# A change to a kernel

A Trainium2 kernel in raw Bass. Each change is traced through the code before it is run; then its result is given, and at the end why.

## The inputs

The reference program's inputs, by name, type and shape:

~~~text
x: float32 [8, 256, 1024]
condB_codebook: float32 [8]
itok_B_2_6: int32 [8]
L0_cond_weight: float32 [1024, 1024]
L0_cond_scale_log: float32 [1024, 8, 1]
L0_cond_lora_A: float32 [64, 1024]
L0_cond_lora_B: float32 [1024, 64]
L1_cond_W_gate: float32 [2752, 1024]
L1_cond_W_up: float32 [2752, 1024]
L1_cond_W_down: float32 [1024, 2752]
L1_cond_A_gate: float32 [1, 16, 16, 1024]
L1_cond_B_gate: float32 [1, 16, 2752, 16]
L1_cond_A_up: float32 [1, 16, 16, 1024]
L1_cond_B_up: float32 [1, 16, 2752, 16]
L1_cond_A_down: float32 [1, 16, 16, 2752]
L1_cond_B_down: float32 [1, 16, 1024, 16]
~~~

## The kernel

This version passes the check below. Parts that the changes do not touch are left out, as marked.

~~~python
import concourse.bass as bass
from concourse import mybir
from contextlib import ExitStack
import numpy as np
def cond_resid_kernel(
    nc: bass.Bass,
    x: bass.AP,
    codebook: bass.AP,
    adapter: bass.AP,
    weight: bass.AP,
    scale_log: bass.AP,
    lora_A: bass.AP,
# ... lines 13 to 23 left out
):
# ... lines 25 to 30 left out
    P = 128
    NB, SEQ, D = x.shape
    TOK = NB * SEQ
    KD = D // P
    CH = 512
    NC = TOK // CH
# ... lines 37 to 39 left out
    NJ = -(-F1 // P)
    FH = F1 - (NJ - 1) * P
    NR = A_gate.shape[1]
    R = A_gate.shape[2]
    BR = NB * R
    CB = CH // SEQ
    CR = CB * R
    RL = lora_A.shape[0]
    LEVELS = codebook.shape[0]
    NT = LEVELS - 1
    GR = scale_log.shape[1]
    HALF = CH
    SCALE0 = 32.0 / 64.0
    SCALE1 = 0.5
    Q = 32
    NI = P // Q
    DI = D // NI
# ... lines 57 to 75 left out
    def sem(name, stack):
        return stack.enter_context(nc.semaphore(name))
    with ctx:
        def keep(name, shape, dt):
            return ctx.enter_context(nc.sbuf_tensor(name, shape, dt))
        half_of = keep("half_of", [P, CB], f32)
# ... lines 82 to 84 left out
        st = ctx
        XBYTES = 7 * KD // 2 * CH * 4
# ... lines 87 to 95 left out
        qsum = place("qsum", [P, D], f32, S0 + 16384)
        eff = place("eff", [P, D], f32, S0 + 20480)
        lw = place("lw", [P, D], f32, S0 + 24576)
        la = place("la", [P, D], f32r, S0 + 28672)
# ... lines 100 to 108 left out
        lb = place("lb", [P, 2, RL], f32, S0 + 78336)
        minus = place("minus", [P, P], f32r, S0 + 78848)
        lbT = place("lbT", [P, 2, P], f32r, S0 + 79360)
        scale = place("scale", [P, KD, GR], f32, S0 + 80384)
        rscale = place("rscale", [P, KD, GR], f32, S0 + 80640)
        cb = place("cb", [P, LEVELS], f32, S0 + 80896)
# ... lines 115 to 124 left out
        bankA = pb2("bankA")
        bank7 = pb("bank7")
        bank5 = pb("bank5")
        bankC = pb2("bankC")
# ... lines 129 to 143 left out
        s_cb = sem("s_cb", st)
        s_la = sem("s_la", st)
        s_ophi = sem("s_ophi", st)
        s_lalo = sem("s_lalo", st)
        s_lb0 = sem("s_lb0", st)
# ... lines 149 to 171 left out
        s_main = sem("s_main", st)
# ... lines 173 to 184 left out
        TURN = {oc: i for i, oc in enumerate(ORDER)}
        LAST0, LAST1 = TURN[KD - 1, 0], TURN[KD - 1, 1]
# ... lines 187 to 190 left out
        NIT = NC // 2 * NJ
# ... lines 192 to 196 left out
        def wait(eng, s, n):
            if n > 0:
                eng.wait_ge(s, n)
        def rows_of(j):
            return P if j < NJ - 1 else FH
        def jof(it):
# ... lines 203 to 212 stand in the diff
        XORD = R11, T2, R21, T3, T1, T4, R22 = (0, 4, 2, 3, 1, 5, 6)
        xl_at, xh_at, ev_at = base, base + XBYTES, base + 2 * XBYTES
# ... lines 215 to 218 left out
        ev = place("ev", [P, 2, 4, CH], f32, 2 * XBYTES)
# ... lines 220 to 230 left out
        bs = place("bs", [P, 2, 2, 2 * P], f32r, S0 + 44032)
# ... lines 232 to 237 left out
        s2a = place("s2a", [P, CH], f32, S0 + 69120)
        ts = place("ts", [P, 2, 2, CH], f32r, S0 + 71168)
# ... lines 240 to 246 stand in the diff
        B11, B12, B21, B22 = range(4)
        dt_ = aux("dt", [P, 4, CH], f32, 2)
        araw = aux("araw", [P, 4, DI], f32, 2)
        atr = aux("atr", [P, 4, DI], f32, 4)
        OUT = (bank1[:, :], bankA[:, 1, :], bankA[:, 0, :], bank7[:, :], bank5[:, :], bankC[:, 1, :], bankC[:, 0, :])
        PORD = (M7, M5, M6, M1, M2, M4, M3)
# ... lines 253 to 273 left out
        ADAPT = {M2: (0, 0), M3: (0, 1), M7: (1, 1), M4: (1, None)}
# ... lines 275 to 332 left out
        s_ev = sem("p1_ev", st)
# ... lines 334 to 340 left out
        s_z = sem("p1_z", st)
# ... lines 342 to 348 left out
        s_bs = [sem(f"p1_bs{i}", st) for i in range(2)]
        s_an = sem("p1_an", st)
# ... lines 351 to 357 stand in the diff
        s_mk = sem("p1_mk", st)
        s_fl = sem("p1_fl", st)
        s_lad = sem("p1_lad", st)
        s_xtl = sem("p1_xtl", st)
        s_xsum = sem("p1_xsum", st)
# ... lines 363 to 367 left out
        s_raw = [sem(f"p1_raw{i}", st) for i in range(3)]
        s_dst = [sem(f"p1_dst{i}", st) for i in range(4)]
# ... lines 370 to 384 left out
        with nc.Block() as block:
            @block.sync
            def _(sp):
# ... lines 388 to 417 left out
                def store_wa():
# ... lines 419 to 421 left out
                    for m in range(2):
                        for n in range(4):
                            half, kh = ((0, 0), (1, 0), (1, 1), (0, 1))[n]
# ... lines 425 to 437 left out
                def load_an(it):
                    h, j = it // NJ, jof(it)
                    wait(sp, s_ar, it)
                    for half in range(2):
                        for i in range(NI):
                            i_ = min(i, rows_of(j) // Q - 1)
                            sp.dma_start(an[i * Q:(i + 1) * Q, half, :, :],
                                         Ad_d[2 * h * CR:2 * (h + 1) * CR, f_at(half, j) + i_ * Q:f_at(half, j) + (i_ + 1) * Q]
                                         .rearrange("(t c) r -> c t r", t=2)).then_inc(s_an, 16)
                def store_bs(it, g):
# ... lines 448 to 459 stand in the diff
                def load_x(q):
                    s = XORD[q]
# ... lines 462 to 464 left out
                    if s in (R11, R21):
                        src = XR_d[2, (0 if s == R11 else KH):(KH if s == R11 else KD), :, :]
# ... lines 467 to 502 left out
                def store_s(it, n):
                    h, j = it // NJ, jof(it)
                    rows = rows_of(j)
                    sp.wait_ge(s_as, 4 * it + n + 1)
                    sp.dma_start(LT_d[(M5, M6, M3, M7)[n], h, j, 0:rows, :],
                                 (s1a[:, :], s2a[:, :], s2a[:, :], ev[:, 1, 1, :])[n][0:rows, :]).then_inc(s_sst[n], 16)
# ... lines 509 to 544 left out
                def load_rb(pi, h, signal):
                    t, half = ADAPT[PORD[pi]]
# ... lines 547 to 555 left out
                    sp.dma_start(opl[FH:P, R_AT[NJ - 1], :].bitcast(f32), src).then_inc(signal, 16)
# ... lines 557 to 561 left out
                def load_lb(o):
                    for i in range(NI):
                        rows = lora_B[i * DI + o * Q:i * DI + (o + 1) * Q, None, :]
                        sp.dma_start(lb[i * Q:(i + 1) * Q, :, :], rows.to_broadcast([Q, 2, RL])).then_inc(s_lb, 16)
# ... lines 566 to 573 stand in the diff
                    c, kh = m // 2, m % 2
# ... lines 575 to 581 left out
                for i in range(NI):
                    sp.dma_start(scale[i * Q:(i + 1) * Q, 1:KD, :],
                                 scale_log[i * DI + Q:(i + 1) * DI].rearrange("(o r) g u -> r o (g u)", r=Q)).then_inc(s_scr, 16)
# ... lines 585 to 603 left out
                def store_x1(i):
                    o, c = ORDER[i]
                    sp.wait_ge(s_x1t, i + 1)
                    sp.dma_start(XR_d[c, o, :, :], x1t_st[:, i % 2, :]).then_inc(s_x1tst[i % 2], 16)
# ... lines 608 to 612 left out
                for i in range(LAST0):
# ... lines 614 to 628 left out
                    store_x1(i)
# ... lines 630 to 639 stand in the diff
                store_x1(LAST1)
# ... lines 641 to 646 left out
                store_x1(TURN[KD - 2, 2])
                store_x1(TURN[KD - 1, 2])
                store_bs(0, 0)
                store_x1(TURN[KD - 2, 3])
                store_x1(TURN[KD - 1, 3])
# ... lines 652 to 657 stand in the diff
                        sp.wait_ge(s_pd, u)
                        for k in LFIRST.get(u, ()):
                            load_l(k)
                        for k in RFIRST.get(u, ()):
                            load_r(0, k)
                    late_b = it % NJ in (0, 1)
                    if m == 0 and 0 < it < NIT and p == (4 if it % NJ == 1 else 0):
# ... lines 665 to 673 left out
                    if (mm, p) == (7, 1):
# ... lines 675 to 682 stand in the diff
                        if it + 1 < NIT:
# ... lines 684 to 742 left out
            def _(gp):
# ... lines 744 to 761 left out
                def act_sum(it, n):
                    r = slice(0, rows_of(jof(it)))
                    a11, a12, a21, a22 = (ev[r, 1, n_, :] for n_ in range(4))
                    if n == 0:
                        gp.wait_ge(s_av, 3 * it + 3)
                        wait(gp, s_sst[0], 16 * it)
                        ins = tt(s1a[r, :], a12, a22, ALU.add)
                    elif n == 1:
                        gp.wait_ge(s_as, 4 * it + 1)
                        wait(gp, s_sst[2], 16 * it)
                        ins = tt(s2a[r, :], s1a[r, :], a11, ALU.subtract)
                    elif n == 2:
                        gp.wait_ge(s_sst[1], 16 * (it + 1))
                        gp.wait_ge(s_as, 4 * it + 2)
                        ins = tt(s2a[r, :], a21, s2a[r, :], ALU.subtract)
                    else:
                        gp.wait_ge(s_al, 4 * it + 3)
                        ins = tt(a12, a11, a12, ALU.subtract)
# ... lines 780 to 835 left out
                gp.memset(ad[:, :, :, :, :, :].bitcast(f32), 0.0).then_inc(s_z, 1)
                for u in range(END + 7):
                    mm, p, it, m = split(u)
                    if u == 1:
# ... lines 840 to 851 stand in the diff
                        act_sum(it - 1, 0)
# ... lines 853 to 855 left out
                    if 7 * m + p == turn[2] and after:
# ... lines 857 to 874 left out
            def _(act):
                def hi(v):
                    mm, p, it, m = split(v)
                    rows = P
                    s, n = ((s_tr, 1), (s_sum, 2), (s_tr, 4), (s_sum, 3), (s_sum, 1), (s_tr, 3), (s_sum, 4))[p]
                    if s is s_tr:
                        block_ready(act, mm, n)
                    else:
                        act.wait_ge(s, 4 * mm + n)
                    wait(act, s_pd, v - RING + 1)
                    nc.scalar.copy(rh[:, v % RING, 0:KH * rows], wsrc(mm, RSRC[p])).then_inc(s_hi, 1)
                def x_hi(h, q):
                    s = XORD[q]
                    if s in (R11, R21, R22):
                        act.wait_ge(s_x[q], 16 * (h + 1))
# ... lines 890 to 896 stand in the diff
                        ins = nc.scalar.copy(xh[:, s, k:k + 2, :], xr[:, s, k:k + 2, :])
                        ins.then_inc(s_xhi, 1)
                def load_wa(mm):
# ... lines 900 to 905 left out
                    if h == 1:
                        act.wait_ge(s_tlo, 4)
# ... lines 908 to 913 left out
                def b_hi(n):
                    act.wait_ge(s_bt, 2 * n + 2)
                    for g in range(2):
                        wait(act, s_bs[g], 96 * n)
                    w = 2 * rows_of(jof(n))
                    nc.scalar.activation(bh[:, 0:w], bt[:, 0:w], ACT.Copy, scale=SCALE1).then_inc(s_bh, 1)
                def a_hi(n):
                    it, q = n // 4, n % 4
                    r = slice(0, rows_of(jof(it)))
                    act.wait_ge(s_av, 3 * it + (1, 2, 3, 3)[q])
                    wait(act, s_tdm, n)
# ... lines 925 to 937 stand in the diff
                        act.wait_ge(s_dtr, 4 * 5)
                    else:
                        for i in range(4):
                            act.wait_ge(s_dst[i], 16 * NJ)
                    for t in range(2):
                        nc.scalar.copy(td_s[2 * t * CR:(2 * t + 1) * CR, :], bankT[(2 * t + 1) * CR:(2 * t + 2) * CR, :]).then_inc(s_mk, 1)
                def store_raw(it, q):
                    h, j = it // NJ, jof(it)
                    r = slice(0, rows_of(j))
                    act.wait_ge(s_av, 3 * it + q + 1)
                    act.dma_start(LT_d[(M1, M4, M2)[q], h, j, r, :], ev[r, 1, (0, 3, 2)[q], :]).then_inc((s_a11, s_a22, s_a21)[q], 16)
                def act_tail(u, at_):
                    mm, p, it, m = split(u)
# ... lines 951 to 964 stand in the diff
                def load_res(n, part):
                    q, h, t = RES[n]
                    if part == 0:
                        wait(act, s_res, n - 1)
# ... lines 969 to 974 left out
                def rb_hi(pi):
                    act.wait_ge(s_rb, 16 * sum(prod in ADAPT for prod in PORD[:pi + 1]))
                    nc.scalar.copy(oph[FH:P, R_AT[NJ - 1], :], opl[FH:P, R_AT[NJ - 1], :].bitcast(f32)).then_inc(s_rbh, 1)
                def r_hi(pi, k):
                    rows = k_rows(PORD[pi], k)
                    act.wait_ge(s_r[k], r_count(pi, k))
                    nc.scalar.copy(oph[0:rows, R_AT[k], :], opl[0:rows, R_AT[k], :].bitcast(f32)).then_inc(s_rh, 1)
                def l_hi(n):
# ... lines 983 to 991 stand in the diff
                    act.dma_start(nat[0][:, kh, :, :],
                                  x_tok[0:CH, kh * CH:(kh + 1) * CH].rearrange("(t p) d -> p t d", p=P)).then_inc(s_xn[0][kh], 16)
                def lb_hi(o):
                    act.wait_ge(s_trL, o + 1)
                    act.wait_ge(s_delta, o)
                    nc.scalar.copy(lbT[:, 0, :], bankB(o)).then_inc(s_lbhi, 1)
                def nat_hi(u):
                    act.wait_ge(s_trX, u + 1)
                    nc.scalar.copy(lxh[u // KD][:, u % KD, :], bank_of(u)).then_inc(s_hiX, 1)
# ... lines 1001 to 1018 left out
                def bd_copy(o):
                    act.wait_ge(s_trM, o + 1)
                    if o > 0:
                        act.wait_ge(s_bdst, 16 * o)
                    nc.scalar.activation(bd_st[:, :], bankM[:, 0:P], ACT.Copy, scale=SCALE1).then_inc(s_bd, 1)
# ... lines 1024 to 1038 left out
                for i in range(LAST0):
                    for k in range(KD):
# ... lines 1041 to 1045 left out
                        for o in range(1, KD):
# ... lines 1047 to 1050 left out
                            if g == BUILD[o] + LATER[o] and o < KD - 1:
                                if o + 2 < KD:
                                    lb_hi(o + 2)
                                bd_copy(o - 1)
                    out_x1(i)
                bd_copy(KD - 2)
# ... lines 1057 to 1070 stand in the diff
                out_x1(TURN[KD - 2, 3])
                x_hi(0, 2)
                out_x1(TURN[KD - 1, 3])
                x_hi(0, 3)
                for u in range(END):
# ... lines 1076 to 1078 left out
                    if RING <= u + RING - 1 < 7 * NM:
                        hi(u + RING - 1)
                    if u <= 2:
                        x_hi(0, u + 4)
                    if 7 * (NM // 2) - 4 <= u < 7 * (NM // 2) + 3:
                        x_hi(1, u - 7 * (NM // 2) + 4)
                    if p == 5 and mm in (4, 5):
# ... lines 1086 to 1096 stand in the diff
                        act.wait_ge(s_ar, it + 1)
                        wait(act, s_tdm, 4 * it)
                        wait(act, s_z, 1)
                        for t in range(2):
                            ins = nc.scalar.copy(ad[:, :, t, t, 0, :], ar[:, :, t, :])
                        ins.then_inc(s_adh, 1)
                    if live and p == 0:
                        act.wait_ge(s_pd, u + 1)
                        wait(act, s_ev, 4 * (mm - 1) + 1)
                        if m == 0:
                            wait(act, s_ad, it)
                        nc.scalar.copy(tm[:, :], bank1[:, :]).then_inc(s_t, 1)
                    if live and first(it):
# ... lines 1110 to 1117 stand in the diff
                        if live and m == 1 and p == 0:
                            silu(it, 2)
                    if live and m == 1 and p in (3, 5) and not first(it):
                        store_raw(it, p // 2 - 1)
                    for x_ in SPLIT.get(u, ()):
# ... lines 1123 to 1146 left out
            def _(dve):
                dv = nc.vector
                def w_tr(mm, n):
                    half, kh = ((0, 0), (1, 0), (1, 1), (0, 1))[n]
# ... lines 1151 to 1154 left out
                    if n in (0, 2):
                        wait(dve, s_wst[n], 16 * mm)
                    wait(dve, s_sum, 4 * (mm - 1) + (3, 3, 3, 4)[n])
                    wait(dve, s_lo, 7 * (mm - 1) + (1, 4, 6, 7)[n])
                    src = wn[:, half * (rows // Q):(half + 1) * (rows // Q), kh * DI // 2:(kh + 1) * DI // 2].rearrange("p a (k r) -> p k a r", r=Q)
                    dv.transpose(wsrc(mm, n), src).then_inc(s_tr, 1)
                def lo(v):
                    mm, p, it, m = split(v)
                    rows = P
                    dve.wait_ge(s_hi, v + 1)
                    dv.tensor_tensor(rl[:, v % RING, 0:KH * rows], wsrc(mm, RSRC[p]),
                                     rh[:, v % RING, 0:KH * rows].bitcast(f32), ALU.subtract).then_inc(s_lo, 1)
# ... lines 1167 to 1173 stand in the diff
                                         xh[:, s, k:k + 2, :].bitcast(f32), ALU.subtract).then_inc(s_xlo, 1)
                def take(mm, p):
                    it, m = mm // 2, mm % 2
                    r = slice(0, P)
                    e = ev[r, m, :, :]
                    dve.wait_ge(s_pd, 7 * mm + p + 1)
                    if p == 2:
                        dve.wait_ge(s_t, mm + 1)
                        if m == 1:
                            wait(dve, s_a11, 16 * it)
                            wait(dve, s_sst[3], 16 * it)
                        else:
                            wait(dve, s_av, 3 * it)
                        dv.tensor_tensor(e[:, 0:2, :], bankA[r, :, :], tm[r, None, :].to_broadcast([r.stop, 2, CH]),
                                         ALU.add).then_inc(s_ev, 1)
                    if p == 3:
                        if m == 1:
                            wait(dve, s_a21, 16 * it)
                            wait(dve, s_as, 4 * it)
                        dve.wait_ge(s_ev, 4 * mm + 1)
                        dv.tensor_tensor(e[:, 2, :], bank7[r, :], e[:, 1, :], ALU.add).then_inc(s_ev, 1)
                    if p == 4:
                        if m == 1:
                            wait(dve, s_a22, 16 * it)
                        dve.wait_ge(s_ev, 4 * mm + 2)
# ... lines 1199 to 1204 stand in the diff
                    dve.wait_ge(s_bn, 64 * (n + 1))
                    for g in range(2):
                        wait(dve, s_bs[g], 96 * n)
                    w = 2 * rows_of(jof(n))
                    dv.transpose(bt[:, 0:w], bn[:, 0:w // Q, :].rearrange("p a r -> p (a r)")).then_inc(s_bt, 2 if first(n) else 1)
                def b_sub(n):
# ... lines 1211 to 1214 left out
                    dv.tensor_tensor(bt[2 * CR:4 * CR, 0:b], bt[2 * CR:4 * CR, 0:b], bt[2 * CR:4 * CR, b:2 * b],
                                     ALU.subtract).then_inc(s_bt, 1)
                def b_lo(n):
                    dve.wait_ge(s_bh, n + 1)
                    w = 2 * rows_of(jof(n))
                    dv.scalar_tensor_tensor(out=bt[:, 0:w].bitcast(f32r), in0=bt[:, 0:w], scalar=SCALE1,
# ... lines 1221 to 1227 stand in the diff
                        dve.wait_ge(s_x[3], 16)
# ... lines 1229 to 1274 stand in the diff
                    base = 2 * MK * h
                    rows = [slice(i * CR, (i + 1) * CR) for i in range(4)]
                    for t in range(2):
                        mine = rows[2 * t]
                        dve.wait_ge(s_mk, base + 2)
                        dv.tensor_tensor(td_s[mine, :], bankT[mine, :], td_s[mine, :], ALU.add).then_inc(s_mk, 1)
                def make_td(h, t):
                    mine = slice(2 * t * CR, (2 * t + 1) * CR)
                    dve.wait_ge(s_mk, 2 * MK * h + 4)
                    for b in range(CB):
                        part = td_s[mine, b * SEQ:(b + 1) * SEQ]
                        ins = dv.tensor_scalar(part, part, half_of[mine, b:b + 1], None, ALU.mult)
                    ins.then_inc(s_mk, 1)
                def ad_lo(it):
                    dve.wait_ge(s_adh, it + 1)
                    for t in range(2):
                        ins = dv.tensor_tensor(ad[:, :, t, t, 1, :], ar[:, :, t, :], ad[:, :, t, t, 0, :].bitcast(f32),
# ... lines 1292 to 1305 left out
                def dve_tail(u, at_):
                    mm, p, it, m = split(u)
                    for q in range(3):
                        if (7 * m + p) == at_[q] and 0 <= it - 1 < NIT:
                            a_lo(4 * (it - 1) + q + 1)
# ... lines 1311 to 1337 left out
                def evict(r, t, nres):
# ... lines 1339 to 1341 left out
                    for q in TARGETS[PORD[r // 2]]:
                        c = c_tile(q, r % 2, t)
                        if r < 2:
                            ins = dv.tensor_copy(c, BANK2[r % 2][t])
                        else:
                            ins = dv.tensor_tensor(c, BANK2[r % 2][t], c, ALU.add)
                    ins.then_inc(s_ev2, 1)
                nconst = [0]
                def lb_lo(o):
                    if o > 0:
                        dve.wait_ge(s_lbhi, o)
                    dv.tensor_tensor(lbT[:, 1, :], bankB(o), lbT[:, 0, :].bitcast(f32), ALU.subtract).then_inc(s_lblo, 1)
                def settle(ins):
                    nconst[0] += 1
                    ins.then_inc(s_dc, 1)
                    dve.wait_ge(s_dc, nconst[0])
# ... lines 1358 to 1367 stand in the diff
                settle(dv.tensor_scalar_max(thr[:, 1:2], thr[:, 0:1], 1e-8))
                settle(dv.reciprocal(thr[:, 2:3], thr[:, 1:2]))
                settle(dv.tensor_scalar(cbt[:, :], cb[:, :], thr[:, 2:3], None, ALU.mult))
# ... lines 1371 to 1376 stand in the diff
                lb_lo(0)
                def t(i):
# ... lines 1379 to 1469 left out
                    w_tr(0, n)
                lo(0)
# ... lines 1472 to 1489 stand in the diff
                    if RING <= u + RING - 2 < 7 * NM:
                        lo(u + RING - 2)
# ... lines 1492 to 1495 left out
                    if (mm, p) == (6, 3):
                        dve.wait_ge(s_wa, 16 * NI * 4)
# ... lines 1498 to 1501 left out
                    if 0 <= mm < NM and first(it) and p in (4, 6):
                        ts_lo(it // NJ, m, p // 6)
                    if u <= 3:
                        x_lo(0, u + 3)
                    if 7 * (NM // 2) - 3 <= u < 7 * (NM // 2) + 4:
# ... lines 1507 to 1515 stand in the diff
                    if m == 0 and 0 <= it + 1 < NIT:
                        n = it + 1
                        if p == (5 if late_b else 3):
                            b_tr(n)
                        if p == (6 if late_b else 4):
                            b_sub(n)
                        if p == 6 and not late_b:
                            b_lo(n)
                    if m == 1 and 0 <= it < NIT:
                        if p == (4 if it % NJ == 1 else 3):
                            dve.wait_ge(s_an, 128 * (it + 1))
                            dve.wait_ge(s_ev, 4 * mm + 1)
                            dv.transpose(tm[:, 0:P],
                                         an[:, :, :, :].rearrange("p f t r -> p (f t r)")).then_inc(s_ar, 1)
                        if p == 6 and it % NJ != NJ - 1:
# ... lines 1531 to 1543 left out
                    if mm == NM // 2 + 4 and p in (3, 4):
                        make_td(0, p - 3)
# ... lines 1546 to 1570 stand in the diff
                        else:
                            r_lo(0, int(x_[1:]))
# ... lines 1573 to 1604 left out
            def _(pe):
                te = nc.tensor
                OPND = (R11, T2, R21, T3, T1, T4, R22)
                def product(u, signal):
                    mm, p, it, m = split(u)
                    for k in range(KH):
                        cols = slice(k * P, (k + 1) * P)
# ... lines 1612 to 1617 left out
                def ts_ready(h, m, t):
                    pe.wait_ge(s_ts, 4 * h + 2 * m + t + 1)
                    pe.wait_ge(s_tlo, 4 * h + 2 * m + t + 1)
                def lora(u):
                    mm, p, it, m = split(u)
                    h, rows = it // NJ, rows_of(jof(it))
                    half, t = {2: (0, 0), 4: (1, 1), 5: (1, 0), 6: (0, 1)}[p]
                    ts_ready(h, m, t)
# ... lines 1626 to 1641 stand in the diff
                    rows = rows_of(j)
                    half, t = ((0, 0), (1, 1), (0, 1), (1, 0))[q]
# ... lines 1644 to 1646 left out
                    begin, end = first(it) and q == 0, it % NJ == NJ - 1 and q == 3
                    if begin:
                        wait(pe, s_mk, 4 * h)
                    lhs = ad[0:rows, half, t, :, :, :].rearrange("p s h n -> p (s h n)")
                    te.matmul(bankT[:, :], lhs, ah[0:rows, :], start=begin, stop=False)
                    te.matmul(bankT[:, :], lhs, al[0:rows, :], start=False, stop=end).then_inc(s_tdm, 1)
                def td_at(u, at_):
                    mm, p, it, m = split(u)
                    for q in range(4):
                        if 7 * m + p == at_[q] and 0 <= it - 1 < NIT:
                            td(4 * (it - 1) + q)
# ... lines 1658 to 1693 left out
                def nat_minus(u):
                    pe.wait_ge(s_hiX, u + 1)
                    te.matmul(bank_of(u), minus[:, :], lxh[u // KD][:, u % KD, :], start=False, stop=True,
                              skip_group_check=True).then_inc(s_neg, 1)
# ... lines 1698 to 1708 left out
                def ident_add(o):
                    pe.wait_ge(s_dq, QS * o + 2)
                    for i in range(NI):
                        h, at_ = (i * DI + o * Q) // HALF, (i * DI + o * Q) % HALF
                        last = te.matmul(bankD[h][:, at_:at_ + Q], minus2[:, :], minus[:, i * Q:(i + 1) * Q], start=False, stop=True,
                                         skip_group_check=True)
# ... lines 1715 to 1777 left out
                        bd_tr(KD - 1)
# ... lines 1779 to 1793 stand in the diff
                        wait(pe, s_ev, 4 * (mm - 1) + (0, 1, 1, 2, 3, 4, 4)[p])
                    if u == 4:
                        pe.wait_ge(s_x1t, NORD)
                    product(u, first(it) or p in (0, 1, 3))
                    if not first(it) and p in (2, 4, 5, 6):
                        lora(u)
                for n in range(NSTEP):
# ... lines 1801 to 1809 left out
                    for t in range(TT):
# ... lines 1811 to 1818 left out
                        out_ = BANK2[r % 2][t]
# ... lines 1820 to 1846 left out
~~~

## The check

Each version is built for the chip and then run in the instruction-level simulator with its race detector on. The run must end, and the outputs must be finite and agree with the reference within bounds. A version can fail by a data race, a semaphore race, a deadlock, NaN or inf, wrong values, a read of memory that it has not written, or a refusal by the build. The simulator fills memory that was never written with NaN and refuses most reads of bytes that still belong to an earlier tile. The race detector takes semaphore waits and drains, with what follows from them, as order. Queue order serves between TensorE's matmuls and transposes, except in the row-tile case below; on another engine it does not order a compute instruction's write after an earlier compute instruction's read, whatever the distance. It also counts as data races, when nothing orders them, two engines on one PSUM bank and 32-partition quadrant, reads included; two matmuls from different row tiles of one tiling mode into one bank and quadrant; and two Pool instructions in which different Q7 cores both read or both write the same 16 partitions, the cores being counted from each operand's start partition. A wait on an engine's compute instruction covers its earlier compute instructions. Most reads of SBUF or PSUM bytes last written under another tensor's name are refused, padding included.

## Change 1, to the kernel above

~~~diff
--- before.py
+++ after.py
@@ -203,10 +203,8 @@
             return (it - 1) % NJ
         def first(it):
             return it % NJ == 0
-        LATE = ((0, 0, 0), (2, 1, 0), (3, 1, 1), (1, 0, 1))
-        LATE_BANK = ((bankC[0:FH, 1, :], bankC[0:FH, 0, :], bankA[0:FH, 1, :], bankA[0:FH, 0, :]),
-                     (bank7[0:FH, :], bank5[0:FH, :], bankC[0:FH, 1, :], bankC[0:FH, 0, :]))
-        LATE_AT = {8: (0, 0), 9: (0, 1), 11: (0, 2), 12: (0, 3), 14: (1, 0), 15: (1, 1), 16: (1, 2), 17: (1, 3)}
+        RIDE = {8: 0, 14: 1}
+        LATE = {10: 0, 16: 1}
         def f_at(half, j):
             return j * 2 * P + half * rows_of(j)
         s_tdst = sem("s_tdst", ctx)
@@ -240,7 +238,6 @@
         ad = place("ad", [P, 2, 2, 2, 2, Q], f32r, S0 + 79360)
         def aux(name, shape, dt, at):
             return nc.alloc_sbuf_tensor_at(name, shape, dt, offset=aux_at + at * CH * 4)
-        tx = aux("tx", [P, CH], f32, 2)
         td_s = aux("td_s", [P, CH], f32, 0)
         xt = aux("xt", [P, 4, CH // 2], f32, 0)
         dn = aux("dn", [P, D // Q, Q], f32, 0)
@@ -351,7 +348,6 @@
         s_ar = sem("p1_ar", st)
         s_adh = sem("p1_adh", st)
         s_ad = sem("p1_ad", st)
-        s_tc = sem("p1_tc", st)
         s_th = sem("p1_th", st)
         s_tlo = sem("p1_tlo", st)
         s_ts = sem("p1_ts", st)
@@ -448,12 +444,13 @@
                     wait(sp, s_bl, it + 1)
                     wait(sp, s_pd, 7 * (2 * (it - 1) + g + 1))
                     if it % NJ == 1:
-                        sp.wait_ge(s_lad, 8 * (it // NJ) + 4 * (g + 1))
+                        sp.wait_ge(s_fl, 4 * (it // NJ) + 2 * g + 2)
                     for t in range(2):
                         q = 2 * t + g
                         for blk in range(3):
                             src, w = bh[:, :].bitcast(f32) if blk < 2 else bt[:, :], 2 * rows_of(jof(it))
-                            sp.dma_start(bs[blk * CR:(blk + 1) * CR, g, t, 0:w].bitcast(f32),
+                            at_ = (0, CR, 3 * CR)[blk]
+                            sp.dma_start(bs[at_:at_ + CR, g, t, 0:w].bitcast(f32),
                                          src[q * Q:(q + 1) * Q, 0:w]).then_inc(s_bs[g], 16)
                 def load_raw(c, o0, o1, s, signal):
                     sp.dma_start(xr[:, s, 0:o1 - o0, :], XR_d[c, o0:o1, :, :].rearrange("k p n -> p k n")).then_inc(signal, 16)
@@ -566,8 +563,11 @@
                 def load_weight(o):
                     for i in range(NI):
                         sp.dma_start(lw[i * Q:(i + 1) * Q, :], weight[i * DI + o * Q:i * DI + (o + 1) * Q, :]).then_inc(s_lw, 16)
+                sp.dma_start(cb[:, :], codebook.rearrange("(o n) -> o n", o=1).to_broadcast([P, LEVELS])).then_inc(s_cb, 16)
+                for i in range(NI):
+                    sp.dma_start(lb[i * Q:(i + 1) * Q, :, :],
+                                 lora_B[i * DI:i * DI + Q, None, :].to_broadcast([Q, 2, RL])).then_inc(s_lb0, 16)
                 sp.dma_start(qsum[0:RL, :], lora_A).then_inc(s_la, 16)
-                sp.dma_start(cb[:, :], codebook.rearrange("(o n) -> o n", o=1).to_broadcast([P, LEVELS])).then_inc(s_cb, 16)
                 for i in range(NI):
                     sp.dma_start(scale[i * Q:(i + 1) * Q, 0, :], scale_log[i * DI:i * DI + Q].rearrange("r g u -> r (g u)")).then_inc(s_sc, 16)
                 def load_nat(m):
@@ -630,10 +630,11 @@
                 sp.wait_ge(s_gat1, 3 * NB * 16)
                 load_bn(0)
                 load_bd(KD - 1)
-                store_x1(LAST0)
                 stored(sp, KH * NC)
+                sp.wait_ge(s_main, LAST0 + 1)
                 load_raw(0, 0, KH, 0, s_x[0])
                 load_raw(1, 0, KH, 3, s_x[3])
+                store_x1(LAST0)
                 stored(sp, TURN[KD - 2, 0] + 1)
                 load_raw(0, KH, KD - 1, 2, s_x[2])
                 store_bd(KD - 2)
@@ -652,6 +653,8 @@
                 store_bs(0, 1)
                 load_bn(1)
                 load_an(0)
+                def sums_at(it):
+                    return (6, 7, 8, 10) if first(it - 1) else (1, 2, 4, 8) if it == NJ else (1, 2, 4, 6)
                 for u in range(END):
                     mm, p, it, m = split(u)
                     if u in LFIRST or u in RFIRST:
@@ -675,8 +678,8 @@
                         store_wa()
                     if 7 * (NM // 2 - 1) <= u < 7 * (NM // 2):
                         load_x(u - 7 * (NM // 2 - 1))
-                    if 0 <= it - 1 < NIT and 7 * m + p in ((5, 6, 7, 9) if first(it - 1) else (1, 2, 4, 6)):
-                        store_s(it - 1, ((5, 6, 7, 9) if first(it - 1) else (1, 2, 4, 6)).index(7 * m + p))
+                    if 0 <= it - 1 < NIT and 7 * m + p in sums_at(it):
+                        store_s(it - 1, sums_at(it).index(7 * m + p))
                     if m == 1 and p == 4 and it != NJ - 1:
                         if it + 2 < NIT:
                             load_bn(it + 2)
@@ -840,12 +843,12 @@
                         stored(gp, NORD)
                         gp.wait_ge(s_bdst, 16 * KD)
                         gp.wait_ge(s_sum, 4)
-                        gp.memset(ts[3 * CR:P, :, :, :].bitcast(f32), 0.0).then_inc(s_z, 1)
+                        gp.memset(ts[2 * CR:3 * CR, :, :, :].bitcast(f32), 0.0).then_inc(s_z, 1)
                         gp.wait_ge(s_z, 2)
-                        gp.memset(bs[3 * CR:P, :, :, :].bitcast(f32), 0.0).then_inc(s_z, 1)
+                        gp.memset(bs[2 * CR:3 * CR, :, :, :].bitcast(f32), 0.0).then_inc(s_z, 1)
                         gp.wait_ge(s_z, 3)
                     after = 0 <= it - 1 < NIT
-                    turn = (4, 4, 6, 8) if first(it - 1) else (1, 1, 3, 5)
+                    turn = (5, 5, 7, 9) if first(it - 1) else (1, 1, 3, 7) if it == NJ else (1, 1, 3, 5)
                     if p == 0 and 0 <= mm < NM:
                         w_s4(mm)
                     if 7 * m + p == turn[0] and after:
@@ -890,7 +893,7 @@
                         if h == 0 and s != R11:
                             act.wait_ge(s_last, 1 + (s == R22))
                     elif h == 0:
-                        act.wait_ge(s_xsum, {T1: 1, T3: 2, T2: 3, T4: 4}[s])
+                        act.wait_ge(s_xsum, {T1: 1, T2: 2, T4: 3, T3: 4}[s])
                     else:
                         act.wait_ge(s_x[q], 16 + 16 * (s == T3))
                     for k in range(0, KH, 2):
@@ -925,13 +928,15 @@
                     nc.scalar.copy(ah[r, :], ev[r, 1, (0, 3, 1, 2)[q], :]).then_inc(s_ah, 1)
                 def ts_hi(h, m, t):
                     n = 4 * h + 2 * m + t
-                    act.wait_ge(s_tc, n + 1)
+                    act.wait_ge(s_ev, 4 * 2 * NJ * h + 4 * m + (1, 3)[t])
                     if n == 0:
                         act.wait_ge(s_bdst, 16 * KD)
                         stored(act, NORD)
-                    mine = tx[2 * CR:3 * CR, :]
-                    nc.scalar.copy(ts[2 * CR:3 * CR, t, m, :], mine).then_inc(s_th, 1)
-                    nc.scalar.copy(ts[0:CR, t, m, :], mine).then_inc(s_ts, 1)
+                    for rows, signal in ((slice(FH, P), s_th), (slice(0, CR), s_ts)):
+                        for b in range(CB):
+                            cols = slice(b * SEQ, (b + 1) * SEQ)
+                            ins = nc.scalar.activation(ts[rows, t, m, cols], ev[FH:P, m, 3 * t, cols], ACT.Copy, scale=half_of[FH:P, b:b + 1])
+                        ins.then_inc(signal, 1)
                 def td_copy(h):
                     act.wait_ge(s_tdm, 4 * NJ * (h + 1))
                     if h == 0:
@@ -951,14 +956,14 @@
                     if 0 <= it - 1 < NIT:
                         if 7 * m + p in at_:
                             a_hi(4 * (it - 1) + at_.index(7 * m + p) + 1)
-                        if first(it - 1) and m == 0 and p in (3, 4, 5):
-                            store_raw(it - 1, p - 3)
+                        if first(it - 1) and m == 0 and p in (4, 5, 6):
+                            store_raw(it - 1, p - 4)
                         if not first(it - 1) and m == 0 and p == 1:
                             store_raw(it - 1, 2)
                 def silu(it, n):
                     r = slice(0, rows_of(jof(it)))
                     if first(it):
-                        act.wait_ge(s_lad, 8 * (it // NJ) + (1, 3, 4)[n])
+                        act.wait_ge(s_lad, 2 * (it // NJ) + 1)
                     act.wait_ge(s_ev, 4 * 2 * it + (1, 3, 4)[n])
                     q = (slice(0, 1), slice(3, 4), slice(1, 3))[n]
                     nc.scalar.activation(ev[r, 0, q, :], ev[r, 0, q, :], ACT.Silu).then_inc(s_sg, 1)
@@ -983,9 +988,6 @@
                     rows = k_rows(PORD[n // NJ // 2], n % NJ)
                     act.wait_ge(s_l[n % NL], 16 * (n // NL + 1))
                     nc.scalar.copy(oph[0:rows, L_AT[n % NL], :], opl[0:rows, L_AT[n % NL], :].bitcast(f32)).then_inc(s_lh, 1)
-                for i in range(NI):
-                    act.dma_start(lb[i * Q:(i + 1) * Q, :, :],
-                                  lora_B[i * DI:i * DI + Q, None, :].to_broadcast([Q, 2, RL])).then_inc(s_lb0, 16)
                 for i in range(NI):
                     act.dma_start(lw[i * Q:(i + 1) * Q, :], weight[i * DI:i * DI + Q, :]).then_inc(s_lw0, 16)
                 for kh in range(2):
@@ -1057,14 +1059,14 @@
                 hi(0)
                 out_x1(LAST0)
                 hi(1)
+                hi(2)
+                b_hi(0)
                 out_x1(LAST1)
-                x_hi(0, 0)
-                bd_copy(KD - 1)
-                b_hi(0)
-                hi(2)
                 hi(3)
                 hi(4)
                 load_wa(1)
+                x_hi(0, 0)
+                bd_copy(KD - 1)
                 out_x1(TURN[KD - 2, 2])
                 out_x1(TURN[KD - 1, 2])
                 x_hi(0, 1)
@@ -1086,11 +1088,11 @@
                         load_wa(NH + mm - 4)
                     if live and m == 1 and p == 4 and not first(it):
                         a_hi(4 * it)
-                    if 0 <= it - 1 < NIT and first(it - 1) and (m, p) == (0, 2):
+                    if 0 <= it - 1 < NIT and first(it - 1) and (m, p) == (0, 3):
                         a_hi(4 * (it - 1))
                     if (mm, p) == (NM // 2 + 1, 3):
                         td_copy(0)
-                    act_tail(u, (5, 7, 9) if first(it - 1) else (0, 4, 7) if it == NJ else (0, 3, 6))
+                    act_tail(u, (6, 8, 10) if first(it - 1) else (2, 5, 8) if it == NJ else (0, 3, 6))
                     if (m, p) == ((1, 0) if it % NJ in (0, 1) else (0, 5)) and it + 1 < NIT:
                         b_hi(it + 1)
                     if live and m == 1 and p == (5 if it % NJ == 1 else 4):
@@ -1110,8 +1112,8 @@
                         if (m, p) == (1, 6):
                             for n in range(3):
                                 silu(it, n)
-                        if p in (4, 6):
-                            ts_hi(it // NJ, m, p // 6)
+                        if p in (3, 5):
+                            ts_hi(it // NJ, m, p // 5)
                     else:
                         if live and m == 0 and p in (3, 5):
                             silu(it, p // 2 - 1)
@@ -1167,7 +1169,7 @@
                 def x_lo(h, q):
                     s = XORD[q]
                     if h == 0:
-                        dve.wait_ge(s_xsum, {R11: 1, T3: 2, T2: 4, T1: 3, R21: 4, R22: 3, T4: 4}[s])
+                        dve.wait_ge(s_xsum, {R11: 1, T2: 3, R21: 3, T3: 4, T1: 2, T4: 3, R22: 4}[s])
                     for k in range(0, KH, 2):
                         dve.wait_ge(s_xhi, 2 * (7 * h + q) + k // 2 + 1)
                         dv.tensor_tensor(xl[:, s, k:k + 2, :], xr[:, s, k:k + 2, :],
@@ -1199,6 +1201,8 @@
                         dv.tensor_tensor(e[:, 1:4:2, :], bank5[r, None, :].to_broadcast([r.stop, 2, CH]), e[:, 1:3, :],
                                          ALU.add).then_inc(s_ev, 1)
                     if p == 6:
+                        if first(it):
+                            dve.wait_ge(s_fl, 4 * (it // NJ) + 2 * m + 1)
                         dve.wait_ge(s_ev, 4 * mm + 3)
                         dv.tensor_tensor(e[:, 1:3, :], bankC[r, :, :], e[:, 1:3, :], ALU.add).then_inc(s_ev, 1)
                 def b_tr(n):
@@ -1221,7 +1225,7 @@
                                             in1=bh[:, 0:w].bitcast(f32), op0=ALU.mult, op1=ALU.subtract).then_inc(s_bl, 1)
                 def x_sum(n):
                     r = [xr[:, s, :, :] for s in range(7)]
-                    out_, a, b = ((T1, T3, R11), (T3, R22, T3), (T2, R22, T1), (T4, R21, T2))[n]
+                    out_, a, b = ((T1, T3, R11), (T2, R22, T1), (T4, R21, T2), (T3, R22, T3))[n]
                     if n == 0:
                         dve.wait_ge(s_main, LAST0 + 1)
                         dve.wait_ge(s_x[0], 16)
@@ -1229,46 +1233,35 @@
                     if n == 1:
                         dve.wait_ge(s_x[6], 16)
                         dve.wait_ge(s_last, 2)
-                    if n == 3:
+                    if n == 2:
                         dve.wait_ge(s_x[2], 16)
-                        dve.wait_ge(s_xsum, 3)
-                    elif n > 0:
-                        dve.wait_ge(s_xsum, 1)
+                    if n > 0:
+                        dve.wait_ge(s_xsum, min(n, 2))
                     dv.tensor_tensor(r[out_], r[a], r[b], ALU.subtract).then_inc(s_xsum, 1)
                 def a_lo(n):
                     it, q = n // 4, n % 4
                     r = slice(0, rows_of(jof(it)))
                     dve.wait_ge(s_ah, n + 1)
                     dv.tensor_tensor(al[r, :], ev[r, 1, (0, 3, 1, 2)[q], :], ah[r, :].bitcast(f32), ALU.subtract).then_inc(s_al, 1)
-                def ts_mask(h, m, t):
-                    n = 4 * h + 2 * m + t
-                    dve.wait_ge(s_ev, 4 * 2 * NJ * h + 4 * m + (1, 3)[t])
-                    wait(dve, s_tlo, n)
-                    wait(dve, s_ts, n)
-                    if n == 4:
-                        for i in range(4):
-                            dve.wait_ge(s_dst[i], 16 * 5)
-                        for i in range(3):
-                            dve.wait_ge(s_raw[i], 16 * 5)
-                    dv.tensor_tensor(tx[2 * CR:3 * CR, :].rearrange("p (b s) -> p b s", b=CB),
-                                     ev[FH:P, m, 3 * t, :].rearrange("p (b s) -> p b s", b=CB),
-                                     half_of[FH:P, :, None].to_broadcast([CR, CB, SEQ]), ALU.mult).then_inc(s_tc, 1)
                 def ts_lo(h, m, t):
                     dve.wait_ge(s_th, 4 * h + 2 * m + t + 1)
-                    mine = slice(2 * CR, 3 * CR)
-                    dv.tensor_tensor(ts[CR:2 * CR, t, m, :], tx[mine, :], ts[mine, t, m, :].bitcast(f32), ALU.subtract).then_inc(s_tlo, 1)
-                def late_add(h, m, i):
-                    n = 8 * h + 4 * m + i
-                    b = LATE[i][0]
-                    dve.wait_ge(s_fl, n + 1)
+                    for b in range(CB):
+                        cols = slice(b * SEQ, (b + 1) * SEQ)
+                        ins = dv.scalar_tensor_tensor(out=ts[CR:2 * CR, t, m, cols], in0=ev[FH:P, m, 3 * t, cols],
+                                                      scalar=half_of[FH:P, b:b + 1], in1=ts[FH:P, t, m, cols].bitcast(f32),
+                                                      op0=ALU.mult, op1=ALU.subtract)
+                    ins.then_inc(s_tlo, 1)
+                def late_add(h, m):
+                    dve.wait_ge(s_fl, 4 * h + 2 * m + 2)
                     dve.wait_ge(s_ev, 4 * 2 * NJ * h + 4 * (m + 1))
-                    dv.tensor_tensor(ev[0:FH, m, b, :], LATE_BANK[m][i], ev[0:FH, m, b, :], ALU.add).then_inc(s_lad, 1)
+                    e = ev[0:FH, m, 0:4:3, :]
+                    dv.tensor_tensor(e, bankC[0:FH, :, :], e, ALU.add).then_inc(s_lad, 1)
                 def gated(it, n):
                     r = slice(0, rows_of(jof(it)))
                     q = (slice(0, 1), slice(3, 4), slice(1, 3))[n]
                     dve.wait_ge(s_ev, 4 * (2 * it + 1) + (1, 3, 4)[n])
                     if first(it):
-                        dve.wait_ge(s_lad, 8 * (it // NJ) + 4 + (1, 3, 4)[n])
+                        dve.wait_ge(s_lad, 2 * (it // NJ) + 2)
                     dve.wait_ge(s_sg, 3 * it + n + 1)
                     dv.tensor_tensor(ev[r, 1, q, :], ev[r, 1, q, :], ev[r, 0, q, :], ALU.mult).then_inc(s_av, 1)
                 def take_td(h):
@@ -1358,10 +1351,6 @@
                 dve.wait_ge(s_const, 2)
                 settle(dv.tensor_reduce(out=half_of[:, :], in_=msk[:, :].rearrange("p (b j) -> p b j", b=CB),
                                       axis=AX_X, op=ALU.add))
-                dve.wait_ge(s_la, 16)
-                dv.tensor_copy(la[0:RL, :], qsum[0:RL, :]).then_inc(s_ophi, 1)
-                dve.wait_ge(s_ophi, 1)
-                dv.tensor_tensor(la[RL:P, :], qsum[0:RL, :], la[0:RL, :].bitcast(f32), ALU.subtract).then_inc(s_lalo, 1)
                 dve.wait_ge(s_cb, 16)
                 settle(dv.scalar_tensor_tensor(out=cbt[:, :], in0=cb[:, :], scalar=-1.0, in1=cb[:, :], op0=ALU.mult, op1=ALU.max))
                 settle(dv.reduce_max(thr[:, 0:1], cbt[:, :], AX_X))
@@ -1371,6 +1360,10 @@
                 settle(dv.tensor_tensor(step[:, 0:NT], cbt[:, 0:NT], cbt[:, 1:LEVELS], ALU.add))
                 settle(dv.tensor_scalar(thr[:, 0:NT], step[:, 0:NT], 0.5, None, ALU.mult))
                 settle(dv.tensor_tensor(step[:, 0:NT], cbt[:, 1:LEVELS], cbt[:, 0:NT], ALU.subtract))
+                dve.wait_ge(s_la, 16)
+                dv.tensor_copy(la[0:RL, :], qsum[0:RL, :]).then_inc(s_ophi, 1)
+                dve.wait_ge(s_ophi, 1)
+                dv.tensor_tensor(la[RL:P, :], qsum[0:RL, :], la[0:RL, :].bitcast(f32), ALU.subtract).then_inc(s_lalo, 1)
                 dve.wait_ge(s_trL, 1)
                 dv.tensor_copy(lbT[:, 0, :], bankB(0)).then_inc(s_ophi, 1)
                 dve.wait_ge(s_ophi, 2)
@@ -1472,18 +1465,19 @@
                 b_tr(0)
                 b_sub(0)
                 lo(1)
+                lo(2)
                 b_lo(0)
-                lo(2)
                 lo(3)
                 lo(4)
                 x_sum(0)
                 x_lo(0, 0)
-                for n in range(1, 4):
-                    x_sum(n)
+                x_sum(1)
+                x_sum(2)
                 w_tr(1, 0)
                 w_tr(1, 1)
                 x_lo(0, 1)
                 x_lo(0, 2)
+                x_sum(3)
                 for u in range(END):
                     mm, p, it, m = split(u)
                     r = slice(0, rows_of(jof(it)))
@@ -1507,9 +1501,9 @@
                         x_lo(1, u - 7 * (NM // 2) + 3)
                     if m == 1 and p == 5 and 0 <= it < NIT and not first(it):
                         a_lo(4 * it)
-                    if 0 <= it - 1 < NIT and first(it - 1) and (m, p) == (0, 3):
+                    if 0 <= it - 1 < NIT and first(it - 1) and (m, p) == (0, 4):
                         a_lo(4 * (it - 1))
-                    dve_tail(u, (5, 7, 9) if first(it - 1) else (1, 5, 8) if it == NJ else (1, 4, 7))
+                    dve_tail(u, (6, 8, 10) if first(it - 1) else (4, 6, 9) if it == NJ else (1, 4, 7))
                     late_b = it % NJ in (0, 1)
                     if late_b and (m, p) == (1, 1):
                         b_lo(it + 1)
@@ -1546,25 +1540,25 @@
                     if 0 <= mm < NM:
                         second = it % NJ == 1
                         h = it // NJ
-                        if u % (14 * NJ) in LATE_AT:
-                            late_add(h, *LATE_AT[u % (14 * NJ)])
+                        if u % (14 * NJ) in RIDE:
+                            take(mm - 1, 6)
+                        if u % (14 * NJ) in LATE:
+                            late_add(h, LATE[u % (14 * NJ)])
                         if second and m == 0:
-                            if p in (1, 2, 3):
-                                gated(it - 1, p - 1)
+                            if p in (2, 3, 4):
+                                gated(it - 1, p - 2)
                             for n in {3: (2, 3), 4: (4,), 6: (6,)}.get(p, ()):
                                 take(mm, n)
                         elif second:
-                            for n in {3: (2,), 4: (3, 4), 6: (6,)}.get(p, ()):
+                            for n in {4: (2, 3), 5: (4,), 6: (6,)}.get(p, ()):
                                 take(mm, n)
                             if p > 3:
                                 gated(it, p - 4)
                         else:
-                            if p in (2, 3, 4, 6):
+                            if p in (2, 3, 4) or p == 6 and not first(it):
                                 take(mm, p)
                             if m == 1 and p in (2, 4, 6) and not first(it):
                                 gated(it, p // 2 - 1)
-                            if first(it) and p in (3, 5):
-                                ts_mask(h, m, p // 5)
                     for x_ in SPLIT.get(u, ()):
                         if x_[0] == "l":
                             l_lo(int(x_[1:]))
@@ -1626,16 +1620,20 @@
                     pe.wait_ge(s_bs[m], 96 * (it + 1))
                     te.matmul(OUT[p][0:rows, :], bs[:, m, t, half * rows:(half + 1) * rows], ts[:, t, m, :],
                               start=False, stop=True).then_inc(s_pd, 1)
-                def late_lora(h, m, i):
-                    b, half, t = LATE[i]
+                def short_lora(bank, h, m, half, t, begin):
+                    ts_ready(h, m, t)
+                    pe.wait_ge(s_bs[m], 96 * (NJ * h + 1))
+                    return te.matmul(bank, bs[:, m, t, half * FH:(half + 1) * FH], ts[:, t, m, :],
+                                     start=begin, stop=True, skip_group_check=not begin)
+                def ride_lora(h, m):
                     if h == 0 and m == 0:
                         pe.wait_ge(s_z, 3)
-                    ts_ready(h, m, t)
-                    pe.wait_ge(s_bs[m], 96 * (NJ * h + 1))
-                    pe.wait_ge(s_ev, 4 * 2 * NJ * h + ((4, 4, 5, 5), (6, 7, 8, 8))[m][i])
-                    te.matmul(LATE_BANK[m][i],
-                              bs[:, m, t, half * FH:(half + 1) * FH], ts[:, t, m, :],
-                              start=True, stop=True).then_inc(s_fl, 1)
+                    short_lora(OUT[5][0:FH, :], h, m, 1, 0, False)
+                    short_lora(OUT[6][0:FH, :], h, m, 0, 1, False).then_inc(s_fl, 1)
+                def late_lora(h, m):
+                    pe.wait_ge(s_ev, 4 * 2 * NJ * h + 4 * m + 4)
+                    short_lora(bankC[0:FH, 0, :], h, m, 0, 0, True)
+                    short_lora(bankC[0:FH, 1, :], h, m, 1, 1, True).then_inc(s_fl, 1)
                 def td(n):
                     it, q = n // 4, n % 4
                     h, j = it // NJ, jof(it)
@@ -1779,15 +1777,16 @@
                 for u in range(0, 7 * NM):
                     mm, p, it, m = split(u)
                     h = it // NJ
-                    td_at(u, (5, 7, 9, 11) if first(it - 1) else (0, 4, 7, 10) if it == NJ else (0, 3, 6, 9))
-                    if u % (14 * NJ) in LATE_AT:
-                        late_lora(h, *LATE_AT[u % (14 * NJ)])
+                    td_at(u, (6, 8, 10, 12) if first(it - 1) else (2, 5, 8, 11) if it == NJ else (0, 3, 6, 9))
+                    if u % (14 * NJ) in RIDE:
+                        ride_lora(h, RIDE[u % (14 * NJ)])
+                    if u % (14 * NJ) in LATE:
+                        late_lora(h, LATE[u % (14 * NJ)])
                     pe.wait_ge(s_lo, u + 1)
                     if mm in (0, NM // 2):
                         pe.wait_ge(s_xlo, 2 * (7 * h + p + 1))
-                    late = {12: 1, 13: 2, 15: 3, 16: 4, 17: 5, 18: 6, 19: 7, 20: 8}.get(u % (14 * NJ), 0)
-                    if late:
-                        pe.wait_ge(s_lad, 8 * h + late)
+                    if u % (14 * NJ) in (12, 13, 19, 20):
+                        pe.wait_ge(s_lad, 2 * h + u % (14 * NJ) // 7)
                     if p == 0:
                         wait(pe, s_t, mm)
                     else:
~~~

### Trace

**Step 1. Hunks in order.**
- `LATE`, `LATE_BANK`, `LATE_AT` become `RIDE = {8: 0, 14: 1}` and `LATE = {10: 0, 16: 1}`.
- `tx` (aux 2) and `s_tc` go.
- `store_bs`: waits on `s_fl`; third block lands at row `3 * CR`.
- SP preamble: `cb` and the first `lb` load come first; the `lb` load leaves ACT. `store_x1(LAST0)` moves behind two `load_raw` calls that now wait on `s_main`.
- `sums_at` / `turn`: act-sum slots one later; the third also moves at `it == NJ`.
- Pool memsets of `ts`, `bs` cover `2 * CR:3 * CR`.
- `x_hi`, `x_lo`, `x_sum`: new order and counts of `s_xsum`.
- `ts_hi`: masks from `ev` on ACT; `ts_lo` redoes it on DVE; `ts_mask` goes.
- - `act_tail`, `store_raw`, `a_hi`, `a_lo`, `dve_tail`, `td_at` shift; `s_lad` counts 2 per half.
- ACT and DVE preambles reorder `hi`, `b_hi`, `x_hi`, `lo`, `x_sum`, `la`.
- `take` p 6 waits on `s_fl`; `late_add` adds two planes at once.
- DVE loop: `RIDE` take, `gated(it - 1, p - 2)` at p 2, 3, 4, takes of the second pair moved at m = 1.
- PE: `ride_lora`, `late_lora`, waits at u 12, 13, 19, 20.

**Step 2. Shapes.** `half_of[FH:P, :]` was broadcast to `[CR, CB, SEQ]`, so P − FH = CR. Four row blocks of CR transpose into 128 rows, so CR = 32, FH = 96. `first(it)` is it = 0 or NJ, with 96 real rows and adapter rows 96 to 127.

**Step 3. Do the `bs` and `ts` rows still pair?** `at_ = (0, CR, 3 * CR)[blk]` gives b hi at rows 0 and 32, b lo at 96. `ts` holds hi at 0, lo at 32, zero at 64, hi at 96. Products are hi·hi, hi·lo, lo·hi, 0·0. The zero rows precede their first use through `pe.wait_ge(s_z, 3)` in `ride_lora`.

**Step 4. New operands.** In `ts_lo` the inputs `ev[FH:P]`, `ts[FH:P]` and the scalar `half_of[FH:P]` all start at partition 96, so the Trainium skill's "VectorE: DVE Perf Modes" hang over inputs in two quadrants does not arise. `ts[FH:P]` is written under its own name, and `dve.wait_ge(s_th, ...)` covers that. The ACT copies start at 96 and write 96 or 0, with 32 rows. Nothing illegal appears.

**Step 5. Do ride and late corrections reach the right planes?** `OUT[5]` is bankC[1], `OUT[6]` is bankC[0]. Take p 6 adds bankC[0] to plane 1 and bankC[1] to plane 2. Ride puts (half 1, t 0) in `OUT[5]` → plane 2, and (0, 1) in `OUT[6]` → plane 1. These equal the old entries (2,1,0) and (1,0,1). Late puts (0,0) and (1,1) in bankC[0], [1], and `0:4:3` gives planes 0 and 3. The old list agrees. Ride uses `start=False` on columns that the product has just written, so it accumulates by the PSUM page's bit rule.

**Step 6. Counts of `s_fl` and `s_lad`.** Per h, `s_fl` is ride m0 = 1, late m0 = 2, ride m1 = 3, late m1 = 4. Take p 6 waits for 1 and 3, `late_add` for 2 and 4, `store_bs(1, g)` for 2 and 4: all match. `s_lad` reaches 1 and 2, and the PE waits 12//7 = 1, 13//7 = 1, 19//7 = 2, 20//7 = 2 guard the next bankC products.

**Step 7. First trips around the ride.** At u = 8 PE needs `s_tlo` 2, from DVE u = 4 and 6. These need `ts_hi` at ACT u = 3 and 5, which need `s_ev` 1 and 3 from takes at DVE u = 2 and 4. DVE u = 8 runs `take(0, 6)`, needing `s_pd` 7 and `s_fl` 1. PE u = 10 needs `s_ev` 4, which that take gives. For m = 1 the chain is ride at 14, `take(1, 6)` at DVE 14, late and `late_add` at 16. No cycle here.

**Step 8. `x_sum` order.** T1 = T3 − R11, T2 = R22 − T1, T4 = R21 − T2, T3 = R22 − T3. Waits of `min(n, 2)` are 1, 2, 2, so T2 is complete before T4 reads it, and the old T3 is read before being overwritten. DVE issues sums 0 to 2 before `x_lo(0, 1)` and `x_lo(0, 2)`, each of which waits for 3. ACT waits of 1, 2, 3, 4 match the new ordinals.

**Step 9. DVE at the second pair.** Does moving `gated` one slot later meet the takes at m = 0? The code is now:
`if p in (2, 3, 4): gated(it - 1, p - 2)`
`for n in {3: (2, 3), 4: (4,), 6: (6,)}.get(p, ()): take(mm, n)`
The take dictionary is an unchanged context line. Take with p == 2 and m == 0 has `wait(dve, s_av, 3 * it)`.

By hand, it = 1, m = 0, mm = 2:
- u = 16 (p 2): `late_add(0, 1)` gives `s_lad` 2; `gated(0, 0)` then gives `s_av` = 1.
- u = 17 (p 3): `gated(0, 1)`, `s_av` = 2. Then `take(2, 2)` waits for `s_pd` ≥ 17, `s_t` ≥ 3 and `s_av` ≥ 3.
- u = 18 (p 4): `gated(0, 2)` would give `s_av` = 3, but it lies behind the take in the DVE stream.

Before the change `gated(it - 1, p - 1)` ran at p 1, 2, 3, so the third came at p 3 just ahead of the take.

**Step 10. Can `s_av` get its third count elsewhere?** The only printed increment is the one in `gated`, `.then_inc(s_av, 1)`. The consumers `act_sum` (`3 * it + 3`) and `a_hi` (`3 * it + (1, 2, 3, 3)[q]`) count exactly three per `it`. `gated` has one increment per call, and it = 0 is not served by the other branches: `gated(it, p // 2 - 1)` requires `not first(it)`. So `s_av` stays at 2, and DVE waits on its own later instruction.

**Step 11. Remaining second-pair branch.** At m = 1, `{4: (2, 3), 5: (4,), 6: (6,)}` with `gated(it, p - 4)` after the takes has `s_ev` 1, 3, 4 ready at p 4, 5, 6, so it would hold. The third act-sum slot at `it == NJ` moves from 3 to 7, with its store moving from 4 to 8. The waits formerly in `ts_mask` on `s_dst` and `s_raw` protected `tx`, which no longer exists. Neighbours in left-out lines cannot be judged.

**Step 12. Weighing.** The row layout, plane mapping, `s_fl` and `s_lad` counts and `x_sum` order all hold. The stop at DVE u = 17 depends on no schedule: `take(2, 2)` needs `s_av` 3 while `gated(0, 2)` is queued after it. PE then starves, since at u = 18 it needs `s_ev` 4·1 + 3 + … from mm 2's takes.

Correction to the last clause: at u = 18 (p 4) the PE wait is 4·(2 − 1) + 3 = 7, which is already met. Mm 3's waits, such as `s_ev` ≥ 9 at u = 22, are among what never comes. No printed line shows a race or bad value before that point. The forecast is a hang.

Verdict before the run: it deadlocks (chance of passing: 4 in 100).

### Result

The version deadlocked.

~~~text
DeadlockException: Deadlock detected!
simulate(): machine quiescent with 13 timeline(s) still parked — deadlock:
  Core 0: DVE waits for an instruction of its own.
  Core 0: DVE is stuck at I-7334 (TensorTensor, kernel.py:1189): p1_av (Sem211) is 2 and must be >= 3. DVE I-7345 (TensorTensor, kernel.py:1266) would add 1, but comes 6 instructions after this wait, on the same engine; 63 more instructions would add to it.
  Core 0: SP is stuck at I-476 (DMACopy, kernel.py:504): p1_as (Sem215) is 0 and must be >= 1. PL I-2824 (TensorTensor, kernel.py:771) would add 1, but PL is stuck at it; 87 more instructions would add to it.
  Core 0: PL is stuck at I-2824 (TensorTensor, kernel.py:771): p1_av (Sem211) is 2 and must be >= 3. DVE I-7345 (TensorTensor, kernel.py:1266) would add 1, but comes 6 instructions after I-7334, where DVE is stuck; 63 more instructions would add to it.
  Core 0: PE is stuck
~~~

## Trying a fix

Step 9 found it: `p1_av` stays at 2 because `gated(0, 2)` is queued behind `take(2, 2)`. The same slip sits at `it == 1, m == 1, p == 4`: the `an` transpose waits for `s_ev` 13, which the moved `take(3, 2)` gives only later. The message is cut at PE.

~~~diff
--- before.py
+++ after.py
@@ -1546,10 +1546,12 @@
                             late_add(h, LATE[u % (14 * NJ)])
                         if second and m == 0:
-                            if p in (2, 3, 4):
+                            if p in (2, 3):
                                 gated(it - 1, p - 2)
+                            if p == 3:
+                                gated(it - 1, 2)
                             for n in {3: (2, 3), 4: (4,), 6: (6,)}.get(p, ()):
                                 take(mm, n)
                         elif second:
-                            for n in {4: (2, 3), 5: (4,), 6: (6,)}.get(p, ()):
+                            for n in {3: (2,), 4: (3, 4), 6: (6,)}.get(p, ()):
                                 take(mm, n)
                             if p > 3:
~~~

At u = 17 `gated(0, 2)` finds `s_ev` 8, `s_lad` 2 and `s_sg` 3 without a later DVE instruction, so `s_av` reaches 3 before the take. `take(3, 2)` at p 3 precedes the transpose at p 4. It needs `s_sst[3]`, from the SP store at slot 10, fed by Pool slot 9 and `a_lo(2)` at DVE slot 8; no cycle shows. Bank hazards or waits in left-out lines, hidden by the early stop, remain the risk. Chance of passing: 77 in 100.

The patched version passed the check.

The run confirms that the deadlock is gone; the patched version was not run on a chip. The patch cures the fault: `gated(0, 2)` now precedes the take whose wait is kept. It gives up the change's later gate at p 4 and the later m = 1 takes, whose old slots return. Moving the transpose to p 5 is another possible place to mend, but the slot of `ad_lo` is in left-out lines. No run tested the restored m = 1 take line alone, so its need rests on the code.

## Why change 1 failed

An in-order queue cannot pass a wait when the count it still needs can come only from an instruction that it issues later itself. The rule comes from the code's issue order and from the PSUM page of the Trainium skill, which calls VectorE's queue strict FIFO.

Before the change the gates ran at p 1, 2 and 3, and the third stood just ahead of the take at p 3. For the transpose at p 4, the m = 1 take stood one slot earlier, at p 3.

A chip would therefore hang too (not run).

The trace in hindsight. The forecast was right, and step 9 decided it.

Step 11 is false in "so it would hold". At u = 25 the transpose's `dve.wait_ge(s_ev, 4 * mm + 1)` precedes the take that gives its count, so it would deadlock. The patched version puts that take back at p 3.

Step 11 is also false in "third act-sum slot at `it == NJ` moves from 3 to 7, with its store moving from 4 to 8". The fourth slot moves, 5 to 7, and its store 6 to 8. Step 1 has the same slip in "the third also moves".

Step 12 corrects its own PE claim. PE's actual stop is cut off in the message. The result settles the doubt of step 10 about other increments.

To carry over. When work is moved to later slots of one engine's in-order loop, check every wait in that stream, in moved and unmoved lines, against where its increment is now issued, and go on after the first self-wait.
